# A change to a kernel

A Trainium2 kernel in raw Bass. Each change is traced through the code before it is run; then its result is given, and at the end why.

## The inputs

From the reference program:

~~~python
kernel_name = 'mk_cond_resid_d4_seqx_r4_8e9143'
~~~

The reference program's inputs, by name, type and shape:

~~~text
x: float32 [16, 256, 256]
itok_B_0_7: int32 [16]
condB_zX: float32 [16]
condB_zY: float32 [16]
condB_zR: float32 [16]
fside_BxSxS_0: float32 [16, 256, 256]
itok_B_18_1004: int32 [16]
itok_B_0_2: int32 [16]
L0_cond_weight: float32 [8, 256, 256]
L0_cond_bias: float32 [8, 256]
L2_cond_Wq: float32 [256, 256]
L2_cond_bq: float32 [256]
L2_cond_Wk: float32 [256, 256]
L2_cond_bk: float32 [256]
L2_cond_Wv: float32 [256, 256]
L2_cond_bv: float32 [256]
L2_cond_Wo: float32 [256, 256]
L2_cond_bo: float32 [256]
L2_cond_b_prev: float32 [1, 1, 256]
L2_cond_b_self: float32 [1, 1, 256]
L3_cond_wi: float32 [5, 256, 1024]
L3_cond_wo: float32 [5, 1024, 256]
L3_cond_swi: float32 [2, 256, 1024]
L3_cond_swo: float32 [2, 1024, 256]
L3_cond_g1: float32 [768, 256]
L3_cond_g2: float32 [256, 3]
~~~

## The kernel

This version passes the check below. Parts that the changes do not touch are left out, as marked.

~~~python
from contextlib import ExitStack
import numpy as np
import concourse.bass as bass
from concourse import mybir
ALU = mybir.AluOpType
ACT = mybir.ActivationFunctionType
F32 = mybir.dt.float32
F32R = mybir.dt.float32r
BF16 = mybir.dt.bfloat16
F16 = mybir.dt.float16
I32 = mybir.dt.int32
AX_X = mybir.AxisListType.X
P = 128
B = 16
S = 256
D = 256
C = D // P
H = 16
DH = D // H
SCALE = 1.0 / DH ** 0.5
HALF = H // 2
F = 1024
FC = F // P
NE = 3
CHOSEN = 2
STEPS = 4
# ... lines 27 to 72 left out
        name, _, seq = word.partition(".")
# ... lines 74 to 86 left out
memsets x_lo w_lo s_lo laps x_parts x1 beside x1_parts react bias_q lap setup x2_parts bias_k kp k3 vp self
S0 S1 S2 S3 S4 S5 S6 S7 top0 S8 S9 S10 S11 S12 S13 S14 S15 E1 top1 x_parts.1 x1.1 E3 x1_parts.1 react.1 lap.1 E5 x2_parts.1
shared2 E7 shared4 half kp.1 E11 E13 E14 E15 att k3.1 aT wo x3_parts vp.1 self.1
"""))
OPEN_POOL = list(opening("""
memsets lin0 lin1 qa lin2 qb lin3 ks shared0 shared1 vp shared3a maxima shared3b w_parts.1 x_parts.1 s_parts.1 E0 E2 x1.1 E4 m1 E6 E8 E9 E10
E12 norm qa.1 qb.1 after_att shared5 ks.1 after_x3 shared6 vp.1 shared7
"""))
OPEN_SP = list(opening("""
mask shared2 q0 q1 mask_row q2 k1 k2 load.1 shared4 m0 shared5 shared6 shared7 m1 wi_load E15 kp.1 k3.1 gates
"""))
OPEN_RING = [x for x in OPEN_PE if family(x[0])[0]]
OPEN_BANKS = 5
OPEN_BANK = [n % OPEN_BANKS for n in range(len(OPEN_RING) - 4)] + [n % 2 for n in range(len(RING) - 4, len(RING))]
assert sorted(OPEN_RING) == sorted((x, n) for x in RING for n in range(2 - lag(x)))
assert [x for x, _ in OPEN_RING[-4:]] == RING[-4:]
def closing(text):
    for word in text.split():
        name, _, seq = word.partition(".")
# ... lines 106 to 113 stand in the diff
CLOSE_ACT = list(closing("""
# ... lines 115 to 134 stand in the diff
STAGES = [("e_out", 0, 1), ("gate1", 0, 1), ("raw", 0, 1), ("x3", 0, 1), ("raw", 2, 3), ("ends", 0, 1), ("e_out", 0, 1), ("gate1", 0, 1)]
SHARED = len(STAGES)
SHARED_DVE = 2
SHARED_POOL = SHARED - SHARED_DVE
PARTS = 2 * STEPS
FIRST, LAST = 2, B
def in_turn(i, names):
    for name in names:
        if not isinstance(i, int) or 0 <= i - lag(name) < B:
            yield name, i - lag(name)
NPROB = 3
WARM = 20
BEHIND = 3
BETWEEN = [[h - BEHIND] if h >= BEHIND else [] for h in range(H)]
BETWEEN[HALF + BEHIND + 1] = BETWEEN[HALF + BEHIND] + BETWEEN[HALF + BEHIND + 1]
BETWEEN[HALF + BEHIND] = []
# ... lines 151 to 164 stand in the diff
    order = orders[i] if isinstance(i, int) and i in orders else ("x_parts", "w_parts", "s_parts")
    return order.index(name) + 1
def wait(eng, sem, per_turn, turn, n):
    value = turn * per_turn + n
    if isinstance(value, int) and value <= 0:
        return
    eng.wait_ge(sem, value)
def build(nc, x, side, seq_len, subject, label, z, w0, b0, wqkvo, vecs, wi, wo, swi, swo,
          g1, g2, consts, iota, out):
    with ExitStack() as ctx:
# ... lines 175 to 178 left out
        def sem(name):
            return ctx.enter_context(nc.semaphore(name))
        exp_hi = sb("exp_hi", [P, NE, 2 * C * F], F32R)
        exp_lo = sb("exp_lo", [P, NE, 2 * C * F], F32R)
# ... lines 183 to 185 left out
        gate1 = sb("gate1", [P, NE * C, D])
        gate2 = sb("gate2", [P, C, 3])
# ... lines 188 to 209 left out
        att = sb("att", [P, C, D])
        ak_hi = sb("ak_hi", [P, C, S], F32R)
        ak_lo = sb("ak_lo", [P, C, S], F32R)
# ... lines 213 to 225 left out
        x2b = sb("x2b", [P, C, S])
        x3T = sb("x3T", [P, C, S])
        x3_hi = sb("x3_hi", [P, C, S], F32R)
        x3_lo = sb("x3_lo", [P, C, S], F32R)
# ... lines 230 to 251 left out
        e_out = sb("e_out", [P, NE, C, S])
# ... lines 253 to 255 left out
        gate_s = sb("gate_s", [P, 12])
        y_cols = sb("y_cols", [P, C])
# ... lines 258 to 260 left out
        front_bank = [bank("front0"), bank("front1")]
        pv = ctx.enter_context(nc.psum_tensor("pv", [P, C, 512], F32))
        pv_bank = [pv[:, t, :] for t in range(C)]
        hid_bank = [bank("hid0"), bank("hid1")]
# ... lines 265 to 293 left out
        x2b_done = sem("x2b_done")
# ... lines 295 to 306 left out
        x3_done = sem("x3_done")
        x3_copied = sem("x3_copied")
        gate_terms_done = sem("gate_terms_done")
        x3_hi_done = sem("x3_hi_done")
        x3_split = sem("x3_split")
# ... lines 312 to 332 left out
        wo_done = sem("wo_done")
# ... lines 334 to 344 left out
        logits_done = sem("logits_done")
        logits_read = sem("logits_read")
        gate_exp = sem("gate_exp")
        gate_set = sem("gate_set")
        scaled = sem("scaled")
        chosen_added = sem("chosen_added")
# ... lines 351 to 356 stand in the diff
        ones_done = sem("ones_done")
        early_link = sem("early_link")
        attention_link = sem("attention_link")
        rest_link = sem("rest_link")
        def front_psum(name, i):
            if isinstance(i, int) and (name, i) in OPEN_RING:
                return open_banks[OPEN_BANK[OPEN_RING.index((name, i))]]
            if isinstance(i, int) and i == B - 1:
                return front_bank[CLOSE_RING.index(name) % 2]
            return front_bank[RING.index(name) % 2]
        def gate_psum(c, j):
            return pv_bank[c][:, 0:1] if isinstance(j, int) and j >= B - 2 else out_bank[c][:, S:S + 1]
        def logits_psum(j):
            return pv_bank[0][:, 4:7] if isinstance(j, int) and j >= B - 2 else out_bank[0][:, 0:3]
# ... lines 371 to 381 left out
        def chosen_piece(n):
            size, source = C * F // STEPS, raw[:, n % STEPS * C * F // STEPS:(n % STEPS + 1) * C * F // STEPS]
            if n < STEPS:
                at = slice(n * F // STEPS, (n + 1) * F // STEPS)
                hi, lo = (part[:, CHOSEN, 0:C * F].rearrange("p (k f) -> p k f", k=C)[:, :, at] for part in (exp_hi, exp_lo))
                return hi, lo, source.rearrange("p (k f) -> p k f", k=C)
            at = slice(C * F + (n - STEPS) * size, C * F + (n - STEPS + 1) * size)
# ... lines 389 to 392 left out
        def staged(n):
# ... lines 394 to 398 left out
            kind, first, second = STAGES[n]
            return halves[kind][first], halves[kind][second]
        def halves_of_piece(n):
            at, half = shared_piece(n), C * F // 4
# ... lines 403 to 413 left out
        def _(sp):
# ... lines 415 to 434 left out
            def load_shared(n):
                e, part = n // 4, n % 2
                for m, dest in enumerate(staged(n)):
# ... lines 438 to 440 left out
                    else:
                        chunks = F // 4
                        at = slice((2 * part + m) * chunks, (2 * part + m + 1) * chunks)
                        sp.dma_start(dest.rearrange("p (f d) -> p f d", d=D),
                                     swo[e, at].rearrange("(f p) d -> p f d", p=P)).then_inc(shared_in[n], 16)
            def stage(name, i):
# ... lines 447 to 456 left out
                elif name == "kp":
# ... lines 458 to 461 left out
                    sp.dma_start(k_rows[MASK_ROW:MASK_ROW + 1, :, :],
                                 mask_dram[bass.ds(i, 1), :].unsqueeze(1).to_broadcast([1, H, S])).then_inc(mask_placed, 16)
# ... lines 464 to 471 left out
                elif name in ("m0", "m1"):
                    half = int(name[1])
                    wait_freed(sp, i, name)
                    sp.dma_start(q_rows[ROWS_MAX:ROWS_EXP, half * HALF:(half + 1) * HALF, :], max_rows[:, :]).then_inc(max_placed, 16)
# ... lines 476 to 489 left out
                elif name == "sum":
                    wait(sp, mixed, 1, i, 1)
                    sp.dma_start(out[bass.ds(i, 1)].rearrange("o (c p) t -> p (o c) t", p=P), e_out[:, CHOSEN, :, :]).then_inc(stored, 16)
# ... lines 493 to 495 left out
            def open_stage(name, i):
                if name == "mask":
                    sp.wait_ge(mask_set, 1)
                    sp.dma_start(mask_dram, mask_rows).then_inc(stored, 16)
# ... lines 500 to 506 left out
                elif name == "mask_row":
                    sp.wait_ge(q_rows_set, 2)
                    sp.wait_ge(stored, 16)
                    sp.dma_start(k_rows[MASK_ROW:MASK_ROW + 1, :, :],
                                 mask_dram[0:1, :].unsqueeze(1).to_broadcast([1, H, S])).then_inc(mask_placed, 16)
# ... lines 512 to 533 left out
                    sp.wait_ge(w_split, 2)
                    load_shared(7)
                elif name == "gates":
                    sp.wait_ge(shared_split_dve, SHARED_DVE)
                    sp.wait_ge(w_split, SHARED_POOL)
                    sp.dma_start(gate1[:, :, :], g1.rearrange("(k p) f -> p k f", p=P)).then_inc(gate_in, 16)
# ... lines 540 to 552 stand in the diff
            load_w0(chooser(subject_sb, 0, w0.shape[0]))
            load_small(0, chooser(subject_sb, 0, w0.shape[0]))
            load_s(0)
            sp.dma_start(vec_sb[:, :], vecs).then_inc(vec_in, 16)
            sp.dma_start(x3T[:, 0, :], consts[:, P:3 * P]).then_inc(lap_in, 16)
            load_lin(0)
# ... lines 559 to 564 left out
            sp.dma_start(head_ones[:, :], consts[:, 3 * P:3 * P + C * H]).then_inc(consts_in, 16)
            sp.dma_start(label_sb[:, :], label).then_inc(choice_in, 16)
            load_shared(0)
            load_shared(1)
            sp.wait_ge(consts_set, 1)
            load_shared(3)
            for name, seq in OPEN_SP:
                open_stage(name, seq)
            with sp.Fori(FIRST, LAST) as i:
# ... lines 574 to 585 stand in the diff
                nc.tensor.matmul(acc, w_hi, a_hi, start=first, stop=False)
                nc.tensor.matmul(acc, w_hi, a_lo, start=False, stop=False)
                return nc.tensor.matmul(acc, w_lo, a_hi, start=False, stop=last)
            def linear(n):
                return (lin_hi[:, n, :].rearrange("p (k f) -> p k f", k=C),
                        lin_lo[:, n, :].rearrange("p (k f) -> p k f", k=C))
            def feature_major(psum, w, a_hi, a_lo):
                for c in range(C):
                    for k in range(C):
                        last = product(psum[:, c * S:(c + 1) * S], w[0][:, k, c * P:(c + 1) * P],
                                       w[1][:, k, c * P:(c + 1) * P], a_hi[:, k, :], a_lo[:, k, :], k == 0, k == C - 1)
                return last
            def token_major(psum, w, a_hi, a_lo):
                for t in range(C):
                    for k in range(C):
                        last = product(psum[:, t * D:(t + 1) * D], a_hi[:, k, t * P:(t + 1) * P],
# ... lines 602 to 608 left out
            def open_bank(i, name):
                if isinstance(i, int) and (name, i) in OPEN_RING:
                    at = OPEN_RING.index((name, i))
# ... lines 612 to 615 left out
                if isinstance(i, int) and i == B - 1:
                    at = CLOSE_RING.index(name)
                    wait_freed(pe, i, CLOSE_RING[at - 2] if at >= 2 else RING[at - 2])
# ... lines 619 to 631 left out
            def attend(i, h):
# ... lines 633 to 637 left out
                for t in range(C):
                    acc = pv[:, t, (h % HALF) * VW:(h % HALF + 1) * VW]
                    for k in range(C):
                        at = k * S + t * P
# ... lines 642 to 645 left out
            def front(name, i):
# ... lines 647 to 687 left out
                elif name in ("m0", "m1"):
                    half = int(name[1])
                    wait(pe, max_split, 2, i, half + 1)
                    for t in range(C):
                        last = nc.tensor.transpose(psum[0:3 * HALF, :].bitcast(BF16)[:, t * P:(t + 1) * P],
                                                   m_parts[:, t, half, :], ident_half[:, :])
                elif name[0] == "E":
# ... lines 695 to 697 left out
                    values_behind = isinstance(i, int) and i == 0
# ... lines 699 to 706 left out
                        for g in BETWEEN[h]:
                            attend(i, g)
                        return
                last.then_inc(filled[family(name)[0]], 1)
            def hidden(s, j):
# ... lines 712 to 718 stand in the diff
                    pe.wait_ge(w_split, 4)
                if e == CHOSEN:
                    wait(pe, w_split, PARTS, j, SHARED_POOL + 1 + s % STEPS)
                if s >= 2:
                    wait(pe, hid_split, LSTEPS, j, s - 1)
                psum = hid_bank[s % 2]
# ... lines 725 to 730 stand in the diff
            def project(s, j):
                e = s // STEPS
                (_, hi), (_, lo) = expert_w(exp_hi, e), expert_w(exp_lo, e)
                wait(pe, hid_split, LSTEPS, j, s + 1)
                if s == 0:
                    if isinstance(j, int) and j == B - 1:
                        wait(pe, e_out_done, NE, j - 1, NE)
                    else:
                        wait(pe, logits_read, 1, j, 1)
                    pe.wait_ge(shared_split_dve, 1)
                    pe.wait_ge(w_split, 3)
                elif s % STEPS == 0:
                    wait(pe, e_out_done, NE, j, e)
                    pe.wait_ge(w_split, SHARED_POOL)
                for f in range(2):
                    n = 2 * (s % STEPS) + f
                    if e == CHOSEN and f == 0:
                        wait(pe, w_split, PARTS, j, SHARED_POOL + STEPS + 1 + s % STEPS)
                    for c in range(C):
                        last = product(out_bank[c][:, 0:S], hi[:, n, c * P:(c + 1) * P], lo[:, n, c * P:(c + 1) * P],
                                       hid_hi[:, s % 2, f * S:(f + 1) * S], hid_lo[:, s % 2, f * S:(f + 1) * S],
                                       n == 0, n == FC - 1)
                last.then_inc(step_done, 1)
            def rest(name, j):
                if name == "aT":
                    wait(pe, att_done, 1, j, 1)
                    wait(pe, half_done, 1, j, 1)
# ... lines 758 to 764 stand in the diff
                    project(int(name[1:]), j)
                elif name == "gate":
                    wait(pe, gate_terms_done, 1, j, 1)
                    for c in range(C):
                        last = nc.tensor.matmul(gate_psum(c, j), gate_terms[:, c * P:(c + 1) * P], ones[:, :], start=True, stop=True)
# ... lines 770 to 774 left out
                elif name == "gate_b":
                    pe.wait_ge(gate_in, 32)
                    pe.wait_ge(y_cols_done, 1)
                    for c in range(C):
                        for k in range(C):
                            last = nc.tensor.matmul(gate_psum(c, j), gate1[:, k, c * P:(c + 1) * P], y_cols[:, k:k + 1],
                                                    start=False, stop=(k == C - 1))
                    last.then_inc(gate_done, 1)
                elif name == "logits":
# ... lines 784 to 792 left out
                    last.then_inc(logits_done, 1)
            def bias_of_query():
                pe.wait_ge(lin_in[0], 16)
                pe.wait_ge(vec_in, 16)
                for c in range(C):
                    for k in range(C):
                        at = k * D + c * P
# ... lines 800 to 802 left out
            def bias_of_keys():
                pe.wait_ge(lin_in[1], 16)
                for c in range(C):
                    for k in range(C):
                        at = C * D + k * D + c * P
# ... lines 808 to 815 left out
            def fill(count, where):
                pe.wait_ge(consts_set, 1)
                for _ in range(count):
                    nc.tensor.matmul(where[:, 0:S], lap_mats[:, 0:P], lap_mats[:, :], start=True, stop=True)
            def stage(name, seq):
                if family(name)[0] or name == "pvend":
                    front(name, seq)
                else:
                    rest(name, seq)
            for name, seq in OPEN_PE:
# ... lines 826 to 833 left out
                else:
# ... lines 835 to 842 left out
                    elif name == "wo":
                        pe.wait_ge(lin_split, 4)
                    stage(name, seq)
            with pe.Fori(FIRST, LAST) as i:
                for name, seq in in_turn(i, PE_BODY):
                    stage(name, seq)
# ... lines 849 to 855 stand in the diff
        @block.scalar
        def _(act):
            def front(name, i):
                if name == "x_parts":
                    wait(act, x_in, 16, i, 16)
                    nc.scalar.activation(x_hi[:, :, :], x_raw[:, :, :], ACT.Copy).then_inc(in_hi, 1)
                elif name == "w_parts":
                    wait(act, w0_in, 16, i, 16)
                    nc.scalar.activation(p_hi[:, :, :], w0_raw[:, :, :], ACT.Copy).then_inc(in_hi, 1)
                elif name == "s_parts":
                    wait(act, s_in, 16, i, 16)
                    nc.scalar.activation(s_hi[:, :, :], s_raw[:, :, :], ACT.Copy).then_inc(in_hi, 1)
                elif name == "react":
                    wait_freed(act, i, "x1")
                    wait(act, z_done, 1, i, 1)
                    nc.scalar.activation(react[:, :, :], x1T[:, :, :], ACT.Identity, bias=z_mid, scale=z_neg
# ... lines 872 to 885 left out
                elif name == "qa":
                    wait_freed(act, i, "q")
                    nc.scalar.activation(q_parts[0], q_full[:, :, :], ACT.Copy).then_inc(q_part_done, 1)
                elif name == "qb":
                    wait(act, q_rest_done, 1, i, 1)
                    nc.scalar.activation(q_parts[1], q_rest[:, :, :], ACT.Copy).then_inc(q_part_done, 1)
                elif name == "x1_parts":
                    wait_freed(act, i, "x1")
                    nc.scalar.activation(x_hi[:, :, :], x1T[:, :, :], ACT.Copy).then_inc(x1_hi, 1)
                elif name == "x2_parts":
                    wait_freed(act, i, "lap")
                    nc.scalar.activation(x_hi[:, :, :], react[:, :, :], ACT.Copy).then_inc(x2_hi, 1)
# ... lines 898 to 903 left out
                elif name == "kq":
                    wait_freed(act, i, "kp")
                    for c in range(C):
                        nc.scalar.activation(k_parts[1][:, c, :], k_rest[:, c, :], ACT.Copy).then_inc(k_part_done, 1)
                elif name == "vs":
# ... lines 909 to 911 left out
                    nc.scalar.activation(v_self[:, :, :], chunked(front_psum(name, i)), ACT.Copy).then_inc(freed["vs"], 1)
# ... lines 913 to 918 left out
                elif name == "x2b":
                    wait(act, x3_done, 1, i - 1, 1)
                    for c in range(C):
                        last = nc.scalar.activation(x2b[:, c, :], react[:, c, :], ACT.Identity, bias=vec[:, c, BO:BO + 1])
                    last.then_inc(x2b_done, 1)
                elif name in ("m0", "m1"):
                    half = int(name[1])
                    heads = slice(half * HALF, (half + 1) * HALF)
                    wait_filled(act, i, name)
                    wait(act, max_placed, 16 * 2, i, 16 * half)
                    nc.scalar.activation(max_rows[:, :], front_psum(name, i)[0:3 * HALF, :].bitcast(BF16)[:, 0:S], ACT.Copy).then_inc(freed["m"], 1)
                    wait(act, d_self_done, 2, i, half + 1)
                    nc.scalar.activation(p_self[:, :, heads], d_self[:, :, heads], ACT.Exp, scale=SCALE).then_inc(p_self_done, 1)
                elif name[0] == "E":
# ... lines 933 to 938 left out
                    if h not in HI_DVE:
                        if h >= NPROB:
                            wait(act, pv_done, H, i, h - NPROB + 1)
                        last = nc.scalar.activation(prob_hi[:, h % NPROB, :], psum[:, :], ACT.Exp, scale=SCALE)
                    last.then_inc(freed["E"], 1)
            def lin_hi_part(n):
                act.wait_ge(lin_in[n], 16)
                nc.scalar.activation(lin_hi[:, n, :], raw[:, n * C * D:(n + 1) * C * D], ACT.Copy).then_inc(lin_hi_done, 1)
# ... lines 947 to 951 left out
            def chosen_hi_part(n, j):
                wait(act, raw_in[n % STEPS], 32, j, 16 * (1 + n // STEPS))
                hi, _, source = chosen_piece(n)
                nc.scalar.activation(hi, source, ACT.Copy).then_inc(chosen_hi, 1)
            def keep_output(e, j):
                wait(act, step_done, LSTEPS, j, (e + 1) * STEPS)
                if e == 0:
                    wait(act, stored, 16, j, 16)
                for c in range(C):
                    last = nc.scalar.activation(e_out[:, e, c, :], out_bank[c][:, 0:S], ACT.Copy)
                last.then_inc(e_out_done, 1)
            def rest(name, j):
                if name == "aT":
                    wait(act, att_turned, 1, j, 1)
                    for c in range(C):
                        nc.scalar.activation(ak_hi[:, c, :], pv[:, c, 0:S], ACT.Identity, bias=vec[:, c, BV:BV + 1]).then_inc(att_hi_done, 1)
                elif name[0:2] in ("wi", "wo"):
                    chosen_hi_part(int(name[2]) + STEPS * (name[1] == "o"), j)
                elif name[0] == "H":
                    s = int(name[1:])
                    wait(act, hid_filled, LSTEPS, j, s + 1)
                    if s >= 2:
                        wait(act, step_done, LSTEPS, j, s - 1)
# ... lines 975 to 983 stand in the diff
                elif name == "x3_keep":
# ... lines 985 to 990 stand in the diff
                        n = 9 + (e + 1) % NE
                        nc.scalar.activation(e_out[:, e, :, :], e_out[:, e, :, :], ACT.Copy, scale=gate_s[:, n:n + 1]).then_inc(scaled, 1)
            def stage(name, seq):
                if family(name)[0] or name in ("x_parts", "w_parts", "s_parts", "x1_parts", "x2_parts", "react", "qa", "qb", "kq", "x2b"):
                    front(name, seq)
                else:
                    rest(name, seq)
# ... lines 998 to 1018 left out
        def _(dve):
# ... lines 1020 to 1026 left out
            def front(name, i):
# ... lines 1028 to 1032 left out
                if name == "x_parts":
                    wait(dve, small_in, 32, i, 32)
                    linkf(nc.vector.tensor_tensor(z_terms[:, :, :], z_sb[:, :].unsqueeze(1).to_broadcast([P, 2, 4]), z_factors, ALU.mult))
                    nc.vector.tensor_reduce(z_sums[:, :], z_terms[:, :, :], AX_X, ALU.add).then_inc(z_done, 1)
# ... lines 1037 to 1051 left out
                elif name == "lap":
                    wait_filled(dve, i, name)
                    nc.vector.scalar_tensor_tensor(react[:, :, :], psum, z_sb[:, 0:1], react[:, :, :],
                                                   ALU.mult, ALU.add).then_inc(freed["lap"], 1)
# ... lines 1056 to 1058 left out
                elif name == "self":
                    wait_filled(dve, i, name)
                    nc.vector.tensor_copy(s_self[:, :, :], front_psum(name, i)[:, 0:C * H].rearrange("p (t h) -> p t h", h=H)).then_inc(freed["self"], 1)
# ... lines 1062 to 1072 left out
                elif name == "vp":
                    wait(dve, v_hi, 1, i, 1)
                    wait(dve, k_split, 1, i, 1)
                    for t in range(C):
                        v = psum[:, t, :].rearrange("p (h d) -> p h d", d=DH)
                        first, second = (v_cols[:, t, :, n * DH:(n + 1) * DH] for n in range(2))
# ... lines 1079 to 1081 left out
                elif name[0] == "S":
                    h = int(name[1:])
                    wait_filled(dve, i, name)
                    nc.vector.tensor_reduce(s_max[:, :, h:h + 1], psum, AX_X, ALU.max).then_inc(freed["S"], 1)
                elif name in ("top0", "top1"):
                    half = int(name[3])
                    heads = slice(half * HALF, (half + 1) * HALF)
                    own, top = s_self[:, :, heads], s_max[:, :, heads]
                    first, second, third = (m_parts[:, :, half, n * HALF:(n + 1) * HALF] for n in range(3))
                    wait_freed(dve, i, f"S{(half + 1) * HALF - 1}")
                    nc.vector.scalar_tensor_tensor(top, top, 1.0, own, ALU.mult, ALU.max).then_inc(max_done, 1)
                    wait(dve, max_done, 2, i, half + 1)
# ... lines 1094 to 1096 left out
                    nc.vector.scalar_tensor_tensor(third, m_rest[:, :, :], 1.0, second, ALU.mult, ALU.subtract).then_inc(max_split, 1)
                    nc.vector.scalar_tensor_tensor(d_self[:, :, heads], own, 1.0, top, ALU.mult, ALU.subtract).then_inc(d_self_done, 1)
                elif name[0] == "E":
                    h = int(name[1:])
                    wait_freed(dve, i, name)
                    if h in HI_DVE:
                        wait(dve, pv_done, H, i, h - NPROB + 1)
                        linkf(nc.vector.tensor_copy(prob_hi[:, h % NPROB, :], prob[:, h % NPROB, :]))
                    nc.vector.tensor_tensor(prob_lo[:, h % NPROB, :], prob[:, h % NPROB, :], prob_hi[:, h % NPROB, :],
                                            ALU.subtract).then_inc(prob_split_dve, 1)
                elif name == "half":
                    wait(dve, pv_done, H, i, HALF)
# ... lines 1109 to 1115 left out
                    nc.vector.tensor_tensor(den[:, :, heads], sums[:, :, :, 3 * DH], p_self[:, :, heads], ALU.add).then_inc(pv_freed, 1)
                    wait(dve, pv_freed, 1, i, 1)
                    nc.vector.reciprocal(den[:, :, heads], den[:, :, heads]).then_inc(den_done, 1)
                elif name == "att":
                    wait(dve, pv_done, H, i, H)
# ... lines 1121 to 1129 left out
                    for t in range(C):
                        own = v_self[:, t, HALF * DH:D]
                        linkf(nc.vector.tensor_tensor(att[:, t, HALF * DH:D], att[:, t, HALF * DH:D], own, ALU.add))
                    for t in range(C):
                        by_head = att[:, t, HALF * DH:D].rearrange("p (h d) -> p h d", d=DH)
                        last = nc.vector.tensor_tensor(by_head, by_head, den[:, t, heads].unsqueeze(2).to_broadcast([P, HALF, DH]), ALU.mult)
                    last.then_inc(att_done, 1)
            def rest(name, j):
                def linke(ins):
                    link(ins, "rest", j)
                if name == "aT":
                    for c in range(C):
                        wait(dve, att_hi_done, C, j, c + 1)
                        last = nc.vector.scalar_tensor_tensor(ak_lo[:, c, :], pv[:, c, 0:S], vec[:, c, BV:BV + 1],
                                                              ak_hi[:, c, :].bitcast(F32), ALU.add, ALU.subtract)
                    last.then_inc(att_split, 1)
                elif name == "scale":
                    wait(dve, gate_set, 1, j, 1)
# ... lines 1148 to 1153 stand in the diff
                    wait(dve, x3_copied, 1, j, 0)
                    nc.vector.tensor_tensor(x3T[:, :, :], chunked(pv_bank[1]), x2b[:, :, :], ALU.add).then_inc(x3_done, 1)
                elif name == "x3_parts":
                    wait(dve, x3_hi_done, 1, j, 1)
                    nc.vector.tensor_tensor(x3_lo[:, :, :], x3T[:, :, :], x3_hi[:, :, :].bitcast(F32), ALU.subtract).then_inc(x3_split, 1)
                elif name[0] == "H":
                    s = int(name[1:])
                    wait(dve, hid_hi_done, LSTEPS, j, s + 1)
                    nc.vector.scalar_tensor_tensor(hid_lo[:, s % 2, :], hid_bank[s % 2][:, :], 0.0,
                                                   hid_hi[:, s % 2, :].bitcast(F32), ALU.max, ALU.subtract).then_inc(hid_split, 1)
                elif name[0:4] == "gate":
                    e = int(name[4])
                    wait(dve, e_out_done, NE, j, e + 1)
                    if e == 0:
                        dve.wait_ge(gate_in, 32)
                    final = NE - 2 if isinstance(j, int) and j == B - 1 else NE - 1
                    for k in {"": range(C), "a": (0,), "b": (1,)}[name[5:]]:
                        w, y = gate1[:, (e + 1) % NE * C + k, :], e_out[:, e, k, 0:1]
                        if (e, k) == (0, 0):
                            linke(nc.vector.tensor_scalar(gate_terms[:, :], w, y, None, ALU.mult))
                        elif (e, k) == (final, C - 1):
                            nc.vector.scalar_tensor_tensor(gate_terms[:, :], w, y, gate_terms[:, :], ALU.mult, ALU.add
                                                           ).then_inc(gate_terms_done, 1)
                        else:
                            linke(nc.vector.scalar_tensor_tensor(gate_terms[:, :], w, y, gate_terms[:, :], ALU.mult, ALU.add))
                elif name == "relu":
                    wait(dve, gate_done, 1, j, 1)
# ... lines 1181 to 1186 stand in the diff
                    nc.vector.tensor_scalar(gate_s[:, 1:4], logits_psum(j), gate_s[:, 0:1], None, ALU.subtract
                                            ).then_inc(logits_read, 1)
                elif name == "mix":
                    wait(dve, gate_exp, 1, j, 1)
                    linke(nc.vector.tensor_reduce(gate_s[:, 7:8], gate_s[:, 4:7], AX_X, ALU.add))
                    linke(nc.vector.reciprocal(gate_s[:, 8:9], gate_s[:, 7:8]))
                    nc.vector.tensor_scalar(gate_s[:, 9:12], gate_s[:, 4:7], gate_s[:, 8:9], None, ALU.mult).then_inc(gate_set, 1)
            def stage(name, seq):
                if family(name)[0] or name in ("x_parts", "x1_parts", "x2_parts", "react", "k3", "top0", "top1", "half", "att"):
                    front(name, seq)
                else:
                    rest(name, seq)
            def open_stage(name, seq):
                if name == "memsets":
# ... lines 1201 to 1203 left out
                    nc.vector.memset(gate_s[:, :], 0.0).then_inc(logits_read, 1)
                elif name in ("x_lo", "w_lo", "s_lo"):
# ... lines 1206 to 1208 left out
                    nc.vector.tensor_tensor(lo[:, :, :], raw_part[:, :, :], hi[:, :, :].bitcast(F32), ALU.subtract).then_inc(in_split, 1)
                elif name == "laps":
                    dve.wait_ge(lap_in, 16)
                    nc.vector.tensor_copy(lap_mats[:, :], x3T[:, 0, :]).then_inc(consts_set, 1)
                    dve.wait_ge(vec_in, 16)
                elif name == "beside":
# ... lines 1215 to 1217 left out
                    nc.vector.tensor_tensor(beside[:, :, 0:S:S - 1], ends, ends, ALU.add).then_inc(beside_done, 1)
                elif name == "bias_q":
                    dve.wait_ge(bias_done, 1)
                    nc.vector.tensor_tensor(ebias[:, 0, :], pv_bank[0][:, 0:2], vec[:, :, BQ], ALU.add).then_inc(ebias_set, 1)
                elif name == "setup":
                    setup()
                elif name == "bias_k":
                    dve.wait_ge(bias_done, 2)
                    nc.vector.tensor_tensor(ebias[:, 1, :], pv_bank[1][:, 1:4:2], vec[:, :, BK], ALU.add)
                    nc.vector.tensor_tensor(ebias[:, 2, :], pv_bank[1][:, 0:4:2], vec[:, :, BK], ALU.add).then_inc(ebias_set, 1)
# ... lines 1228 to 1238 left out
            def setup():
# ... lines 1240 to 1243 left out
                nc.vector.tensor_scalar(mask_rows, iota_sb, len_f[:, :], MASKED, ALU.is_ge, ALU.mult).then_inc(mask_set, 1)
            def close_stage(name, seq):
                if name == "ones":
                    nc.vector.memset(gate_h[:, :, :], 1.0).then_inc(ones_done, 1)
                elif name == "base":
                    wait(dve, x3_split, 1, seq, 1)
                    wait(dve, e_out_done, NE, seq, 1)
                    nc.vector.tensor_tensor(x3T[:, :, :], x3T[:, :, :], e_out[:, 0, :, :], ALU.add).then_inc(base_done, 1)
                elif name == "first":
                    wait(dve, e_out_done, NE, seq, 2)
                    wait(dve, gate_terms_done, 1, seq, 1)
                    nc.vector.tensor_tensor(e_out[:, 1, :, :], e_out[:, 1, :, :], e_out[:, 0, :, :], ALU.subtract).then_inc(diff_done, 1)
                elif name == "y_cols":
                    wait(dve, step_done, LSTEPS, seq, LSTEPS)
                    for c in range(C):
                        last = nc.vector.tensor_copy(y_cols[:, c:c + 1], out_bank[c][:, 0:1])
                    last.then_inc(y_cols_done, 1)
                elif name in ("second0", "second1"):
                    c = int(name[6])
                    nc.vector.tensor_tensor(e_out[:, CHOSEN, c, :], out_bank[c][:, 0:S], e_out[:, 0, c, :], ALU.subtract).then_inc(diff_done, 1)
                elif name == "relu" and seq == B - 1:
                    wait(dve, gate_done, 1, seq, 1)
                    for c in range(C):
# ... lines 1267 to 1282 stand in the diff
                open_stage(name, seq)
            with dve.Fori(FIRST, LAST) as i:
                for name, seq in in_turn(i, DVE_BODY):
                    stage(name, seq)
            for name, seq in CLOSE_DVE:
                close_stage(name, seq)
            assert all(n == LINKS[stretch] or seq == B - 1 for (stretch, seq), n in linked.items()), linked
        @block.gpsimd
        def _(pool):
            def split_shared(n, parts=(0, 1)):
                pool.wait_ge(shared_hi, n + 1)
                for p in parts:
                    at, source = halves_of_piece(n)[p], staged(n)[p]
                    last = nc.gpsimd.tensor_tensor(exp_lo[:, n // 4, at], source, exp_hi[:, n // 4, at].bitcast(F32), ALU.subtract)
                if 1 in parts:
                    last.then_inc(w_split, 1)
            def split_chosen(n, j):
                wait(pool, chosen_hi, PARTS, j, n + 1)
                hi, lo, source = chosen_piece(n)
                nc.gpsimd.tensor_tensor(lo, source, hi.bitcast(F32), ALU.subtract).then_inc(w_split, 1)
# ... lines 1303 to 1309 left out
            def stage(name, i):
                if name[0:2] in ("wi", "wo"):
                    split_chosen(int(name[2]) + STEPS * (name[1] == "o"), i)
                elif name in ("x_parts", "w_parts", "s_parts"):
# ... lines 1314 to 1316 left out
                    nc.gpsimd.tensor_tensor(lo[:, :, :], raw_part[:, :, :], hi[:, :, :].bitcast(F32), ALU.subtract).then_inc(in_split, 1)
                elif name == "x1":
# ... lines 1319 to 1321 left out
                    nc.gpsimd.tensor_tensor(beside[:, :, 0:S:S - 1], ends, ends, ALU.add).then_inc(beside_done, 1)
                elif name == "qa":
                    wait(pool, q_part_done, 2, i, 1)
                    nc.gpsimd.tensor_tensor(q_rest[:, :, :], q_full[:, :, :], q_parts[0], ALU.subtract).then_inc(q_rest_done, 1)
                elif name == "qb":
                    wait(pool, q_part_done, 2, i, 2)
                    nc.gpsimd.tensor_tensor(q_parts[2], q_rest[:, :, :], q_parts[1], ALU.subtract).then_inc(q_split, 1)
                elif name == "ks":
                    wait_freed(pool, i, "ks")
                    nc.gpsimd.tensor_tensor(ksT[:, :, :], ksT[:, :, :], q_full[:, :, :], ALU.mult).then_inc(qk_done, 1)
                elif name == "sum":
                    y = e_out[:, CHOSEN, :, :]
                    wait(pool, scaled, NE - 1, i, NE - 1)
                    wait(pool, chosen_added, 1, i, 1)
                    nc.gpsimd.tensor_tensor(y, y, e_out[:, 0, :, :], ALU.add).then_inc(mix_link, 1)
                    wait(pool, mix_link, 1, i, 1)
                    nc.gpsimd.tensor_tensor(y, y, e_out[:, 1, :, :], ALU.add).then_inc(mixed, 1)
# ... lines 1339 to 1344 left out
                elif name == "m1":
                    wait(pool, p_self_done, 2, i, 2)
                    own = v_self[:, :, :].rearrange("p t (h d) -> p (t h) d", d=DH)
                    nc.gpsimd.tensor_tensor(own, own, p_self[:, :, :].rearrange("p t h -> p (t h)").unsqueeze(2).to_broadcast([P, C * H, DH]),
                                            ALU.mult).then_inc(own_done, 1)
                elif name == "norm":
# ... lines 1351 to 1353 left out
                    nc.gpsimd.tensor_tensor(att[:, :, cols], att[:, :, cols], v_self[:, :, cols], ALU.add).then_inc(norm_link, 1)
# ... lines 1355 to 1360 left out
                elif name[0] == "E":
                    h = int(name[1:])
                    wait_freed(pool, i, name)
                    nc.gpsimd.tensor_tensor(prob_lo[:, h % NPROB, :], prob[:, h % NPROB, :], prob_hi[:, h % NPROB, :],
                                            ALU.subtract).then_inc(prob_split_pool, 1)
            for name, seq in OPEN_POOL:
# ... lines 1367 to 1376 left out
                elif name == "after_x3":
                    pool.wait_ge(x3_split, 1)
# ... lines 1379 to 1431 left out
~~~

## The check

Each version is built for the chip and then run in the instruction-level simulator with its race detector on. The run must end, and the outputs must be finite and agree with the reference within bounds. A version can fail by a data race, a semaphore race, a deadlock, NaN or inf, wrong values, a read of memory that it has not written, or a refusal by the build. The simulator fills memory that was never written with NaN and refuses most reads of bytes that still belong to an earlier tile.

## Change 1, to the kernel above

~~~diff
--- before.py
+++ after.py
@@ -106,8 +106,8 @@
         yield name, int(seq) if seq else B - lag(name)
 CLOSE_PE = list(closing("""
 H0 H1 S0 S1 P0 S2 S3 H2 S4 S5 P1 S6 S7 H3 S8 P2 m0 H4 S9 S10 P3 S11 E0 H5
-S12 E1 P4 S13 E2 H6 S14 E3 P5 S15 E4 H7 E5 m1 P6 E6 H8 E7
-E8 P7 E9 E10 H9 E11 P8 E12 E13 H10 E14 E15 P9 pvend H11 P10 aT P11 wo fill14
+S12 E1 P4 S13 E2 H6 S14 E3 P5 S15 E4 H7 E5 P6 m1 E6 H8 E7
+E8 P7 E9 E10 H9 E11 P8 E12 E13 H10 E14 E15 P9 pvend H11 P10 aT P11 wo fill6
 H0.15 H1.15 gate P0.15 logits H2.15 P1.15 H3.15 P2.15 H4.15 P3.15 H5.15 P4.15 H6.15 P5.15 H7.15 P6.15 H8.15 P7.15
 H9.15 P8.15 H10.15 P9.15 H11.15 P10.15 gate_a.15 P11.15 fill3 gate_b.15 fill2 logits.15
 """))
@@ -115,20 +115,20 @@
 H0 wi0 H1 x3_keep wi1 H2 wi2 wi3 H3 m0 wo0 H4 P3 wo1 E0 H5 E1 wo2 E2 H6 E3 wo3 E4 H7 E5 m1 E6 H8 E7 E8
 P7 E9 E10 H9 E11 E12 E13 H10 E14 E15 H11 aT P11 x3_parts
 H0.15 wi0.15 H1.15 wi1.15 logits H2.15 sum wi2.15 wi3.15 H3.15 H4.15 P3.15 wo0.15 H5.15 wo1.15 H6.15 wo2.15 H7.15 wo3.15
-H8.15 P7.15 H9.15 H10.15 H11.15 logits.15
+H8.15 P7.15 H9.15 H10.15 H11.15 logits.15 first.15
 """))
 CLOSE_DVE = list(closing("""
 H0 S0 S1 H1 S2 S3 S4 S5 H2 S6 S7 top0 S8 H3 S9 S10 H4 S11 S12 H5 gate0a S13 E1 S14 H6 S15 top1 E3 H7 gate0b E5 H8
-E7 H9 half E11 H10 E13 E14 att H11 aT wo x3_parts gate1 gate2
+E7 half H9 E11 E12 E13 H10 E14 E15 att H11 aT wo x3_parts gate1 gate2
 H0.15 relu H1.15 logits mix H2.15 scale H3.15 ones.15 H4.15 gate0a.15 H5.15 H6.15 H7.15 gate0b.15 H8.15 base.15 H9.15 gate1.15
-H10.15 first.15 H11.15 y_cols.15 second0.15 relu.15 second1.15 logits.15 mix.15 last0.15 last1.15
+H10.15 first.15 H11.15 y_cols.15 second0.15 relu.15 second1.15 logits.15 mix.15 last.15
 """))
 CLOSE_POOL = list(closing("""
-wi0 wi1 wi2 wi3 wo0 m0 wo1 E0 wo2 E2 wo3 E4 E6 E8 m1 E9 E10 E12 norm E15
+wi0 wi1 wi2 wi3 wo0 m0 wo1 E0 wo2 E2 wo3 E4 m1 E6 E8 E9 E10 norm
 wi0.15 wi1.15 sum wi2.15 wi3.15 wo0.15 wo1.15 wo2.15 wo3.15
 """))
 CLOSE_SP = list(closing("""
-wo0 wo1 wo2 m0 wo3 m1 wi_load E15 wo0.15 wo1.15 sum wo2.15 wo3.15 last0.15 last1.15
+wo0 wo1 wo2 m0 wo3 m1 wi_load E15 wo0.15 wo1.15 sum wo2.15 wo3.15 sum.15
 """))
 CLOSE_RING = [x for x, _ in CLOSE_PE if family(x)[0]]
 assert sorted(CLOSE_RING) == sorted(x for x in RING if lag(x) == 1)
@@ -151,14 +151,19 @@
 HI_DVE = (11,)
 LO_DVE = (1, 3, 5, 7, 11, 13, 14)
 LO_DVE_FIRST = (*LO_DVE, 15)
+LO_DVE_LAST = (*LO_DVE, 12, 15)
 def lo_count(seq, h):
     first = isinstance(seq, int) and seq == 0
-    on_dve = [g in (LO_DVE_FIRST if first else LO_DVE) for g in range(H)]
+    last = isinstance(seq, int) and seq == B - 1
+    on_dve = [g in (LO_DVE_FIRST if first else LO_DVE_LAST if last else LO_DVE) for g in range(H)]
     of_dve = on_dve[h]
     n = sum(d == of_dve for d in on_dve[0:h + 1])
     extra = 0 if first else len(LO_DVE_FIRST) - len(LO_DVE)
     return of_dve, (len(LO_DVE) if of_dve else H - len(LO_DVE)), n + (extra if of_dve else -extra)
 BQ, BK, BO, BV, B_PREV, B_SELF, NVEC = range(7)
+X3_ALONE = (B - 1,)
+def alone(j):
+    return isinstance(j, int) and j in X3_ALONE
 LINKS = {"early": 3, "attention": 4 + 5 + len(HI_DVE), "rest": 8}
 def in_place(name, i):
     orders = {1: ("w_parts", "x_parts", "s_parts")}
@@ -351,6 +356,10 @@
         mix_link = sem("mix_link")
         mixed = sem("mixed")
         stored = sem("stored")
+        wo_first = sem("wo_first")
+        x3_first = sem("x3_first")
+        x3_hi_first = sem("x3_hi_first")
+        x3_lo_first = sem("x3_lo_first")
         y_cols_done = sem("y_cols_done")
         base_done = sem("base_done")
         diff_done = sem("diff_done")
@@ -540,13 +549,6 @@
                     sp.dma_start(gate2[:, :, :], g2.rearrange("(k p) f -> p k f", p=P)).then_inc(gate_in, 16)
                 else:
                     stage(name, i)
-            def close_stage(name, i):
-                if name in ("last0", "last1"):
-                    c = int(name[4])
-                    wait(sp, mixed, 1, i, c + 1)
-                    sp.dma_start(out[i, c * P:(c + 1) * P], e_out[:, CHOSEN, c, :]).then_inc(stored, 16)
-                else:
-                    stage(name, i)
             sp.dma_start(subject_sb[:, :], subject).then_inc(choice_in, 16)
             load_x(0)
             sp.wait_ge(choice_in, 16)
@@ -574,12 +576,12 @@
                 for name, seq in in_turn(i, SP_BODY):
                     stage(name, seq)
             for name, seq in CLOSE_SP:
-                close_stage(name, seq)
+                stage(name, seq)
             sp.wait_ge(x_in, 16 * B)
             sp.wait_ge(s_in, 16 * B)
             sp.wait_ge(w0_in, 16 * B)
             sp.wait_ge(small_in, 32 * B)
-            sp.wait_ge(stored, 16 * (B + 2))
+            sp.wait_ge(stored, 16 * (B + 1))
         @block.tensor
         def _(pe):
             def product(acc, w_hi, w_lo, a_hi, a_lo, first, last):
@@ -712,7 +714,10 @@
                 e = s // STEPS
                 (hi, _), (lo, _) = expert_w(exp_hi, e), expert_w(exp_lo, e)
                 if s == 0:
-                    wait(pe, x3_split, 1, j, 1)
+                    if alone(j):
+                        pe.wait_ge(x3_lo_first, X3_ALONE.index(j) + 1)
+                    else:
+                        wait(pe, x3_split, 1, j, 1)
                     pe.wait_ge(w_split, 2)
                 elif s == STEPS:
                     pe.wait_ge(shared_split_dve, 2)
@@ -725,6 +730,8 @@
                 for f in range(2):
                     at = (2 * (s % STEPS) + f) * P
                     for k in range(C):
+                        if alone(j) and (s, f, k) == (0, 0, 1):
+                            wait(pe, x3_split, 1, j, 1)
                         last = product(psum[:, f * S:(f + 1) * S], hi[:, k, at:at + P], lo[:, k, at:at + P],
                                        x3_hi[:, k, :], x3_lo[:, k, :], k == 0, k == C - 1)
                 last.then_inc(hid_filled, 1)
@@ -758,7 +765,16 @@
                     transposed(pv, att).then_inc(att_turned, 1)
                 elif name == "wo":
                     wait(pe, att_split, 1, j, 1)
-                    feature_major(pv_bank[1], linear(3), ak_hi, ak_lo).then_inc(wo_done, 1)
+                    if alone(j):
+                        w_hi, w_lo = linear(3)
+                        for c in range(C):
+                            for k in range(C):
+                                at = slice(c * P, (c + 1) * P)
+                                last = product(pv_bank[1 - c][:, 0:S], w_hi[:, k, at], w_lo[:, k, at], ak_hi[:, k, :], ak_lo[:, k, :],
+                                               k == 0, k == C - 1)
+                            last.then_inc((wo_first, wo_done)[c], 1)
+                    else:
+                        feature_major(pv_bank[1], linear(3), ak_hi, ak_lo).then_inc(wo_done, 1)
                 elif name[0] == "H":
                     hidden(int(name[1:]), j)
                 elif name[0] == "P":
@@ -849,7 +865,7 @@
             at_end = False
             for name, seq in CLOSE_PE:
                 if name[0:4] == "fill":
-                    fill(int(name[4:]), hid_bank[0] if at_end else pv_bank[0])
+                    fill(int(name[4:]), hid_bank[0] if at_end else front_bank[0])
                 else:
                     stage(name, seq)
                 at_end = (name, seq) == ("P11", B - 1) or at_end
@@ -975,9 +991,19 @@
                     nc.scalar.activation(hid_hi[:, s % 2, :], hid_bank[s % 2][:, :], ACT.Relu).then_inc(hid_hi_done, 1)
                 elif name[0] == "P" and int(name[1:]) % STEPS == STEPS - 1:
                     keep_output(int(name[1:]) // STEPS, j)
+                elif name == "logits" and isinstance(j, int) and j == B - 1:
+                    wait(act, logits_read, 1, j, 2)
+                    nc.scalar.activation(gate_s[:, 4:7], logits_psum(j), ACT.Exp, bias=gate_s[:, 0:1]).then_inc(gate_exp, 1)
                 elif name == "logits":
                     wait(act, logits_read, 1, j, 2)
                     nc.scalar.activation(gate_s[:, 4:7], gate_s[:, 1:4], ACT.Exp).then_inc(gate_exp, 1)
+                elif name == "x3_parts" and alone(j):
+                    for c in range(C):
+                        if c == 0:
+                            act.wait_ge(x3_first, X3_ALONE.index(j) + 1)
+                        else:
+                            wait(act, x3_done, 1, j, 1)
+                        nc.scalar.activation(x3_hi[:, c, :], x3T[:, c, :], ACT.Copy).then_inc((x3_hi_first, x3_hi_done)[c], 1)
                 elif name == "x3_parts":
                     wait(act, x3_done, 1, j, 1)
                     nc.scalar.activation(x3_hi[:, :, :], x3T[:, :, :], ACT.Copy).then_inc(x3_hi_done, 1)
@@ -985,6 +1011,10 @@
                     wait(act, x3_done, 1, j, 1)
                     wait(act, chosen_added, 1, j - 1, 1)
                     nc.scalar.activation(x3_kept[:, :, :], x3T[:, :, :], ACT.Copy).then_inc(x3_copied, 1)
+                elif name == "first":
+                    wait(act, gate_set, 1, j, 1)
+                    act.wait_ge(diff_done, 1)
+                    nc.scalar.activation(e_out[:, 1, :, :], e_out[:, 1, :, :], ACT.Copy, scale=gate_s[:, 11:12]).then_inc(scaled, 1)
                 elif name == "sum":
                     wait(act, gate_set, 1, j, 1)
                     for e in (0, 1):
@@ -1148,6 +1178,24 @@
                     y = e_out[:, CHOSEN, :, :]
                     wait(dve, x3_copied, 1, j, 1)
                     nc.vector.scalar_tensor_tensor(y, y, gate_s[:, 9:10], x3_kept[:, :, :], ALU.mult, ALU.add).then_inc(chosen_added, 1)
+                elif name == "wo" and alone(j):
+                    wait(dve, x2b_done, 1, j, 1)
+                    wait(dve, x3_copied, 1, j, 0)
+                    for c in range(C):
+                        if c == 0:
+                            dve.wait_ge(wo_first, X3_ALONE.index(j) + 1)
+                        else:
+                            wait(dve, wo_done, 1, j, 1)
+                        nc.vector.tensor_tensor(x3T[:, c, :], pv_bank[1 - c][:, 0:S], x2b[:, c, :], ALU.add
+                                                ).then_inc((x3_first, x3_done)[c], 1)
+                elif name == "x3_parts" and alone(j):
+                    for c in range(C):
+                        if c == 0:
+                            dve.wait_ge(x3_hi_first, X3_ALONE.index(j) + 1)
+                        else:
+                            wait(dve, x3_hi_done, 1, j, 1)
+                        nc.vector.tensor_tensor(x3_lo[:, c, :], x3T[:, c, :], x3_hi[:, c, :].bitcast(F32), ALU.subtract
+                                                ).then_inc((x3_lo_first, x3_split)[c], 1)
                 elif name == "wo":
                     wait(dve, wo_done, 1, j, 1)
                     wait(dve, x2b_done, 1, j, 1)
@@ -1181,6 +1229,9 @@
                     for c in range(C):
                         last = nc.vector.tensor_scalar(gate_h[:, c, :], gate_psum(c, j).to_broadcast([P, P]), 0.0, None, ALU.max)
                     last.then_inc(gate_relu, 1)
+                elif name == "logits" and isinstance(j, int) and j == B - 1:
+                    wait(dve, logits_done, 1, j, 1)
+                    nc.vector.tensor_reduce(gate_s[:, 0:1], logits_psum(j), AX_X, ALU.max, negate=True).then_inc(logits_read, 1)
                 elif name == "logits":
                     wait(dve, logits_done, 1, j, 1)
                     linke(nc.vector.tensor_reduce(gate_s[:, 0:1], logits_psum(j), AX_X, ALU.max))
@@ -1267,16 +1318,15 @@
                         last = nc.vector.scalar_tensor_tensor(gate_rows[:, c, :], gate_psum(c, seq).to_broadcast([P, NE]), 0.0, gate2[:, c, :],
                                                               ALU.max, ALU.mult)
                     last.then_inc(gate_relu, 1)
-                elif name in ("last0", "last1"):
-                    c = int(name[4])
-                    y = e_out[:, CHOSEN, c, :]
+                elif name == "last":
+                    y = e_out[:, CHOSEN, :, :]
                     wait(dve, gate_set, 1, seq, 1)
                     dve.wait_ge(base_done, 1)
-                    dve.wait_ge(diff_done, 2 + c)
-                    nc.vector.scalar_tensor_tensor(x3T[:, c, :], e_out[:, 1, c, :], gate_s[:, 11:12], x3T[:, c, :], ALU.mult, ALU.add
-                                                   ).then_inc(mix_link, 1)
-                    wait(dve, mix_link, 1, seq, c + 1)
-                    nc.vector.scalar_tensor_tensor(y, y, gate_s[:, 9:10], x3T[:, c, :], ALU.mult, ALU.add).then_inc(mixed, 1)
+                    dve.wait_ge(diff_done, 3)
+                    nc.vector.scalar_tensor_tensor(y, y, gate_s[:, 9:10], x3T[:, :, :], ALU.mult, ALU.add).then_inc(mix_link, 1)
+                    wait(dve, mix_link, 1, seq, 1)
+                    wait(dve, scaled, NE - 1, seq, 1)
+                    nc.vector.tensor_tensor(y, y, e_out[:, 1, :, :], ALU.add).then_inc(mixed, 1)
                 else:
                     stage(name, seq)
             for name, seq in OPEN_DVE:
~~~

### Trace

**Step 1: the hunks.**
- CLOSE_PE: `P6` moves before `m1`. `fill14` becomes `fill6`.
- CLOSE_ACT: gains `first.15`.
- CLOSE_DVE: `half` moves before `H9`, `E12` and `E15` are added, and `last0.15 last1.15` become `last.15`.
- CLOSE_POOL: loses `E12` and `E15`. `m1` moves before `E6`, and `norm` follows `E10`.
- CLOSE_SP: ends in `sum.15`.
- `lo_count`: uses `LO_DVE_LAST` at seq 15. `X3_ALONE` and `alone` are new.
- Semaphores: `wo_first`, `x3_first`, `x3_hi_first`, `x3_lo_first`.
- SP: `close_stage` is removed, and the final wait is `16 * (B + 1)`.
- PE: `hidden` 0 waits per chunk, `wo` writes `pv_bank[1 - c]`, and the fill goes to `front_bank[0]`.
- ACT: new `logits`, `x3_parts` and `first` for turn 15.
- DVE: split `wo` and `x3_parts`, negated reduce, one `last`.

**Step 2: do the split counts still match at turn 15?** DVE takes E1, 3, 5, 7, 11, 12, 13, 14, 15, and Pool takes E0, 2, 4, 6, 8, 9, 10. These are exactly `LO_DVE_LAST` and its complement. DVE increments before turn 15 are 8 + 14·7 = 106. The helper gives 15·7 + n + 1 = 106 + n. Pool has 8 + 14·9 = 134, and the helper gives 15·9 + n − 1 = 134 + n. Both agree. The wait lines in `attend` and in ACT's E stage are left out, so only the helper's numbers are established.

**Step 3: can the moved close stages lock?** `half` waits for `pv_done` of eight heads. `BETWEEN[10]` is [7], so PE `E10` supplies the eighth. PE reaches it after `P7`, which needs DVE `H7`. Head 7 needs DVE `E7`. Both stand before `half`. PE `H9` comes after `E10` and of DVE needs only `hid_split` of H7. `BETWEEN[11]` is empty and `BETWEEN[12]` is [8, 9], so PE `E12` needs the freed pv, which `half` gives. DVE `E11` waits for nine heads, met inside PE `E12`. P8, ahead of it, needs DVE `H8`, also before `half`.

DVE `E12` needs ACT `E12`, which waits for `pv_done` 10 of the turn. Head 9 supplies that and belongs to Pool `E9`. ACT `E13` waits for head 10, met in PE `E13` with Pool `E10`. PE `E14` takes head 11, and `E15` takes head 12. ACT `E15` waits for 13, and DVE `E15` follows. `pvend` then takes 13 to 15, all split by DVE before `att`. `H10` on DVE follows ACT `E13 H10` and PE `E13 H10`. No cycle appears.

PE `P6` before `m1` needs DVE `H6`, which precedes `S15 top1`. Pool `m1` needs ACT `m1`, which already precedes ACT `E6`, so Pool `E6` loses nothing. Pool `norm` has no later E behind it. P names are not in the ring, because `sorted(CLOSE_RING)` must equal the lag-1 names of RING, so bank parity is unchanged.

**Step 4: is prob_lo slot 0 safe when Pool E9 and DVE E12 share it?** ACT `E12` has `wait(act, pv_done, H, i, 10)`, so head 9 has been consumed. `wait_freed(dve, i, "E12")` carries that order to DVE. E15 follows the same way from head 12.

**Step 5: does the fill hit a bank being read?** `front_bank[0]` was last filled by a ring member near E14 or E15. PE has passed `pvend`, which needs DVE's splits of 14 and 15. Those follow `freed["E"]` of both activations. The reads are finished, and no later stage reads the bank.

**Step 6: the split `wo`, turn 15.** c = 0 goes to `pv_bank[1]` and increments `wo_first` to 1. c = 1 goes to `pv_bank[0]` and brings `wo_done` to 16. Is `pv_bank[0]` still holding a live aT result? `wait(pe, att_split, 1, j, 1)` follows DVE's reads of both chunks, each after ACT's `att_hi_done`. While DVE reads bank 1, PE writes bank 0, so the bank collision that the Trainium skill's PSUM page warns of does not arise. Each bank holds one group, so `start` clears nobody else's bits. The gate of turn 14 writes column 0 of both banks, but after `H0.15`, whose `x3_split` wait of 16 follows DVE's last read of them.

**Step 7: x3T, x3_hi and x3_lo by chunk.** DVE writes x3T chunk 0 after `x3_copied` 15, the copy of turn 14. ACT's chunk 0 waits for `x3_first` 1. ACT `P11` of turn 14 stands before it with twelve `step_done`, so PE has finished with the old x3_hi and x3_lo. DVE's x3_lo chunk 0 waits for `x3_hi_first`, which also orders DVE's own x3T write before its read through ACT. Chunk 1 runs the same through `x3_done` 16 and `x3_hi_done` 16.

PE `H0.15` waits for `x3_lo_first` 1 and uses k = 0 only. At `(s, f, k) == (0, 0, 1)` it waits for `x3_split` 16. For f = 1 both chunks are already covered. `hid_bank[0]` was last read for H10, and P10 has waited for that split.

**Step 8: the last logits.** `logits_read` is 1 from the memset plus 16, which is 17, and ACT waits 15 + 2 = 17. DVE writes −max to gate_s column 0. ACT computes exp(logits − max) from `pv_bank[0][:, 4:7]`. An fp32 PSUM input and a [P, 1] bias are legal for ScalarE. Even a negate applied to the inputs would leave the normalised softmax the same mathematically. DVE's read of the bank ends before ACT's starts, and PE issues nothing after it. Columns 4:7 were last read by `mix` of 14, earlier on DVE. The dropped links fall under `or seq == B - 1`.

**Step 9: `first` and `last`.** ACT waits for `gate_set` 16 and `diff_done` 1. The increments of `diff_done` all come from DVE in order, the first being e1 − e0. It scales by column 11, the weight that the old code used. `scaled` is 30 after turn 14 and 31 now, and DVE waits 15·2 + 1 = 31. The result is base + g9·(e2 − e0) + g11·(e1 − e0), as before.

Could DVE's `mix_link` satisfy Pool's wait of 15? Pool's sum of 14 leads to the store. ACT's `keep_output(0, 15)` waits for `stored` 256, `e_out_done` follows, then DVE `base`. DVE's increment is therefore later, and its wait of 16 is exact. `diff_done` 3 and `mix_link` also cover the two same-engine reads of `y` after writes.

**Step 10: the store.** `mixed` reaches 15 + 1 = 16, and SP's `sum.15` waits 16. `stored` totals 16 for the mask plus 256, which is 272 = 16·17. The slice `bass.ds(15, 1)` is in bounds.

**Step 11: forecast.** No printed line yields a fault. The riskiest new access is PE's write of `pv_bank[0]` in the split `wo`. It is closed before by `att_split` and after by the `x3_split` wait inside `H0.15`. The residual risk lies in the omitted E-stage and norm waits. A pass is expected.

Verdict before the run: it passes the check (chance of passing: 88 in 100).

### Result

The version passed the check. It also gave the right result on a Trainium2 chip.

## Why change 1 passed

A near version failed with a data race:

~~~text
PsumBankConflict: PSUM bank conflict (core 0): DVE READ(pv) and the earlier PE WRITE(pv) both use PSUM bank 2, partitions 0-31, and nothing orders them: the earlier instruction is PE instruction #9178 and engine DVE is only synchronized with PE instructions through #9172.
Prior Instruction I-2692 :  PE Matmult out=[dt.float32@pv_set:[[1024, 128], [1, 256]]] in=[dt.float32r@lap_mats_set:[[256, 128], [1, 256]], dt.float32r@lap_mats_set:[[256, 128], [1, 128]]] start_tensor_calc=True stop_tensor_calc=True tile_size=(128, 128) tile_position=(0, 0) 
[cut]
~~~

From that version to this one:

~~~diff
--- before.py
+++ after.py
@@ -866,5 +866,5 @@
             for name, seq in CLOSE_PE:
                 if name[0:4] == "fill":
-                    fill(int(name[4:]), hid_bank[0] if at_end else pv_bank[0])
+                    fill(int(name[4:]), hid_bank[0] if at_end else front_bank[0])
                 else:
                     stage(name, seq)
~~~

The easiest place to break is `pv_bank[0]` after the split `wo`. In turn 15, c = 1 writes `pv_bank[1 - c]`, which is `pv_bank[0]`, and DVE then adds that chunk into `x3T`. Its last wait on PE for that read is `wait(dve, wo_done, 1, j, 1)`. `fill6` stands between `wo` and `H0.15` in CLOSE_PE. Its matmuls come after the `wo_done` increment. Their only wait is `pe.wait_ge(consts_set, 1)`, met since the opening, so nothing holds them for DVE's read. The line that keeps this right is `fill(int(name[4:]), hid_bank[0] if at_end else front_bank[0])`.

The near version kept `pv_bank[0]` there. Its message names a PE write with `lap_mats` as both inputs and `[1, 256]` output columns, which is a fill, against a DVE read of `pv`. DVE is synchronized only through #9172. #9178 is six later, so it is likely the last matmul of `fill6`, with #9172 the last of `wo`. The fills would also overwrite data DVE still needs.

The earlier kernel could fill `pv_bank[0]` because its `wo` put both chunks in `pv_bank[1]`, and `att_split` had already closed DVE's older read of bank 0. The deciding rule is in the message and on the Trainium skill's PSUM page: two engines' accesses to one bank and quadrant must be ordered.

The trace in hindsight. The forecast was right, but the reasons were partial. Step 5 checked that `front_bank[0]` was free, yet never said why the fill had to leave `pv_bank[0]`. Step 6 followed the new bank order correctly but skipped the fills between `wo` and `H0.15`. Step 11's "closed before by `att_split` and after by the `x3_split` wait inside `H0.15`" is incomplete: the near version had both waits and still raced, so the fill's destination is the third guard.

The counts recompute: 106 + n, 134 + n, 17, 31 and 272. No step's number is false. Step 2 left the `attend` and E-stage waits open, and step 5 leaned on unprinted head waits. The pass settles those doubts for the simulator, and the correct chip run agrees.

To carry over. When a matmul result moves to another PSUM bank, check every unsynchronized filler matmul issued between the producer and the next wait on the reader, and confirm that none writes the new bank.
